# Second attention phase: part of the copying of transposed probabilities out of PSUM moved from the scalar engine to the vector engine

A Trainium2 kernel in raw Bass, reviewed for correctness before it was run.

## The reference

~~~python
import numpy as np
import jax
import jax.numpy as jnp
def _softmax(x, axis=-1):
    return jax.nn.softmax(x, axis=axis)
def _gelu(x):
    return jax.nn.gelu(x, approximate=True)
def _silu(x):
    return jax.nn.silu(x)
def _sigmoid(x):
    return jax.nn.sigmoid(x)
def _layernorm(x, axis=-1, eps=1e-05):
    m = jnp.mean(x, axis=axis, keepdims=True)
    v = jnp.var(x, axis=axis, keepdims=True)
    return (x - m) / jnp.sqrt(v + eps)
def _scatter_add(tgt, idx, src, axis=0):
    return tgt.at[idx].add(src)
def _segment_sum(src, seg, n):
    return jax.ops.segment_sum(src, seg, n)
kernel_name = 'mk_gnn_ffn_d1_gnn_r8_1f9429'
def setup_inputs(seed: int=0):
    np.random.seed(seed)
    _w = jnp.asarray
    def _rec_inputs():
        import jax
        import jax.numpy as jnp
        _gk = jax.random.key(seed)
        x = -8.776e-05 + 1 * jax.random.normal(jax.random.fold_in(_gk, 1), (2500, 256), jnp.float32)
        _s = jax.random.randint(jax.random.fold_in(_gk, 2), (20000,), 0, 2500, jnp.int32)
        _d = jax.random.randint(jax.random.fold_in(_gk, 3), (20000,), 0, 2500, jnp.int32)
        _loop = jnp.arange(2500, dtype=jnp.int32)
        src = jnp.concatenate([_s, _d, _loop])
        dst = jnp.concatenate([_d, _s, _loop])
        _o = jnp.argsort(dst, stable=True)
        src = src[_o]
        dst = dst[_o]
        return (x, src, dst)
    x, src, dst = _rec_inputs()
    def _L0_gnn_setup():
        import jax, jax.numpy as jnp
        import numpy as np
        N = 2500
        E = 40000
        IN = 256
        H = 4
        C = 64
        D = H * C
        LN_EPS = 1e-05
        key = jax.random.key(seed)
        ks = jax.random.split(key, 8)
        w = lambda k, sh: jax.random.normal(k, sh, jnp.float32) * 0.05
        return {'x': jax.random.normal(ks[0], (N, IN), jnp.float32), 'edge_index': jax.random.randint(ks[1], (2, E), 0, N, dtype=jnp.int32), 'Wq': w(ks[2], (IN, D)), 'bq': jnp.zeros((D,), jnp.float32), 'Wk': w(ks[3], (IN, D)), 'bk': jnp.zeros((D,), jnp.float32), 'Wv': w(ks[4], (IN, D)), 'bv': jnp.zeros((D,), jnp.float32), 'Wskip': w(ks[5], (IN, D)), 'bskip': jnp.zeros((D,), jnp.float32), 'gamma': jnp.ones((D,), jnp.float32), 'beta_ln': jnp.zeros((D,), jnp.float32)}
    _L0_gnn_all = _L0_gnn_setup()
    _L0_gnn_in = {k: v for k, v in _L0_gnn_all.items() if k in ('Wq', 'bq', 'Wk', 'bk', 'Wv', 'bv', 'Wskip', 'bskip', 'gamma', 'beta_ln')}
    del _L0_gnn_all
    def _L0_ffn_setup():
        import jax, jax.numpy as jnp
        import numpy as np
        B, N, D = (16, 512, 256)
        NUM_EXPERTS, TOP_K, HEADS = (4, 2, 4)
        N_EDGES = 131072
        LN_EPS = 1e-05
        def _layernorm(x, g, b):
            mu = x.mean(-1, keepdims=True)
            var = ((x - mu) ** 2).mean(-1, keepdims=True)
            return (x - mu) * jax.lax.rsqrt(var + LN_EPS) * g + b
        def _forward(x, edge_index, W_gat, att_src, att_dst, b_gat, ln_gamma, ln_beta, W1, b1, W2, b2):
            Bc, Nc, Dc = x.shape
            M = Bc * Nc
            x_flat = x.reshape(M, Dc)
            h = (x_flat @ W_gat).reshape(M, HEADS, NUM_EXPERTS)
            loops = jnp.arange(M, dtype=edge_index.dtype)
            src = jnp.concatenate([edge_index[0], loops])
            dst = jnp.concatenate([edge_index[1], loops])
            a_src = (h * att_src).sum(-1)
            a_dst = (h * att_dst).sum(-1)
            e = jax.nn.leaky_relu(a_src[src] + a_dst[dst], negative_slope=0.2)
            e_max = jax.ops.segment_max(e, dst, num_segments=M)
            ee = jnp.exp(e - e_max[dst])
            denom = jax.ops.segment_sum(ee, dst, num_segments=M)
            alpha = ee / (denom[dst] + 1e-16)
            msg = h[src] * alpha[:, :, None]
            agg = jax.ops.segment_sum(msg, dst, num_segments=M).reshape(M, HEADS * NUM_EXPERTS) + b_gat
            scores = _layernorm(agg, ln_gamma, ln_beta).reshape(M, HEADS, NUM_EXPERTS).mean(1)
            scores = scores.reshape(Bc, Nc, NUM_EXPERTS)
            topk_s, topk_i = jax.lax.top_k(scores, TOP_K)
            w = jax.nn.softmax(topk_s, axis=-1)
            out = jnp.zeros_like(x)
            for ei in range(NUM_EXPERTS):
                g = jnp.where(topk_i == ei, w, 0.0).sum(-1)
                hh = jax.nn.gelu(x @ W1[ei] + b1[ei], approximate=False)
                out = out + g[..., None] * (hh @ W2[ei] + b2[ei])
            return out
        key = jax.random.key(seed)
        ks = jax.random.split(key, 8)
        s = 0.05
        return {'x': jax.random.normal(ks[0], (B, N, D), jnp.float32), 'W_gat': jax.random.normal(ks[1], (D, HEADS * NUM_EXPERTS), jnp.float32) * s, 'att_src': jax.random.normal(ks[2], (HEADS, NUM_EXPERTS), jnp.float32) * s, 'att_dst': jax.random.normal(ks[3], (HEADS, NUM_EXPERTS), jnp.float32) * s, 'b_gat': jnp.zeros((HEADS * NUM_EXPERTS,), jnp.float32), 'ln_gamma': jnp.ones((HEADS * NUM_EXPERTS,), jnp.float32), 'ln_beta': jnp.zeros((HEADS * NUM_EXPERTS,), jnp.float32), 'W1': jax.random.normal(ks[4], (NUM_EXPERTS, D, 2 * D), jnp.float32) * s, 'b1': jnp.zeros((NUM_EXPERTS, 2 * D), jnp.float32), 'W2': jax.random.normal(ks[5], (NUM_EXPERTS, 2 * D, D), jnp.float32) * s, 'b2': jnp.zeros((NUM_EXPERTS, D), jnp.float32), 'edge_index': jax.random.randint(ks[6], (2, N_EDGES), 0, B * N, jnp.int32)}
    _L0_ffn_all = _L0_ffn_setup()
    _L0_ffn_in = {k: v for k, v in _L0_ffn_all.items() if k in ('W_gat', 'att_src', 'att_dst', 'b_gat', 'ln_gamma', 'ln_beta', 'W1', 'b1', 'W2', 'b2', 'edge_index')}
    del _L0_ffn_all
    return {'x': x, 'src': src, 'dst': dst, 'L0_gnn_Wq': _L0_gnn_in['Wq'], 'L0_gnn_bq': _L0_gnn_in['bq'], 'L0_gnn_Wk': _L0_gnn_in['Wk'], 'L0_gnn_bk': _L0_gnn_in['bk'], 'L0_gnn_Wv': _L0_gnn_in['Wv'], 'L0_gnn_bv': _L0_gnn_in['bv'], 'L0_gnn_Wskip': _L0_gnn_in['Wskip'], 'L0_gnn_bskip': _L0_gnn_in['bskip'], 'L0_gnn_gamma': _L0_gnn_in['gamma'], 'L0_gnn_beta_ln': _L0_gnn_in['beta_ln'], 'L0_ffn_W_gat': _L0_ffn_in['W_gat'], 'L0_ffn_att_src': _L0_ffn_in['att_src'], 'L0_ffn_att_dst': _L0_ffn_in['att_dst'], 'L0_ffn_b_gat': _L0_ffn_in['b_gat'], 'L0_ffn_ln_gamma': _L0_ffn_in['ln_gamma'], 'L0_ffn_ln_beta': _L0_ffn_in['ln_beta'], 'L0_ffn_W1': _L0_ffn_in['W1'], 'L0_ffn_b1': _L0_ffn_in['b1'], 'L0_ffn_W2': _L0_ffn_in['W2'], 'L0_ffn_b2': _L0_ffn_in['b2'], 'L0_ffn_edge_index': _L0_ffn_in['edge_index']}
def reference(x, src, dst, L0_gnn_Wq, L0_gnn_bq, L0_gnn_Wk, L0_gnn_bk, L0_gnn_Wv, L0_gnn_bv, L0_gnn_Wskip, L0_gnn_bskip, L0_gnn_gamma, L0_gnn_beta_ln, L0_ffn_W_gat, L0_ffn_att_src, L0_ffn_att_dst, L0_ffn_b_gat, L0_ffn_ln_gamma, L0_ffn_ln_beta, L0_ffn_W1, L0_ffn_b1, L0_ffn_W2, L0_ffn_b2, L0_ffn_edge_index):
    import jax
    import jax.numpy as jnp
    def _L0_gnn_ref(x, edge_index, Wq, bq, Wk, bk, Wv, bv, Wskip, bskip, gamma, beta_ln):
        import jax, jax.numpy as jnp
        import numpy as np
        N = 2500
        E = 40000
        IN = 256
        H = 4
        C = 64
        D = H * C
        LN_EPS = 1e-05
        src = edge_index[0]
        dst = edge_index[1]
        q = (x @ Wq + bq).reshape(N, H, C)
        k = (x @ Wk + bk).reshape(N, H, C)
        v = (x @ Wv + bv).reshape(N, H, C)
        scale = 1.0 / jnp.sqrt(jnp.float32(C))
        alpha = jnp.einsum('ehc,ehc->eh', q[dst], k[src]) * scale
        m = jax.ops.segment_max(alpha, dst, num_segments=N)
        m = jnp.where(jnp.isfinite(m), m, 0.0)
        a = jnp.exp(alpha - m[dst])
        denom = jax.ops.segment_sum(a, dst, num_segments=N)
        a = a / (denom[dst] + 1e-16)
        msg = a[:, :, None] * v[src]
        agg = jax.ops.segment_sum(msg, dst, num_segments=N)
        out = agg.reshape(N, D) + (x @ Wskip + bskip)
        out = jax.nn.gelu(out, approximate=False)
        mu = jnp.mean(out, axis=-1, keepdims=True)
        var = jnp.var(out, axis=-1, keepdims=True)
        out = (out - mu) * jax.lax.rsqrt(var + LN_EPS) * gamma + beta_ln
        return out
    def _L0_ffn_ref(x, W_gat, att_src, att_dst, b_gat, ln_gamma, ln_beta, W1, b1, W2, b2, edge_index):
        import jax, jax.numpy as jnp
        import numpy as np
        B, N, D = (16, 512, 256)
        NUM_EXPERTS, TOP_K, HEADS = (4, 2, 4)
        N_EDGES = 131072
        LN_EPS = 1e-05
        def _layernorm(x, g, b):
            mu = x.mean(-1, keepdims=True)
            var = ((x - mu) ** 2).mean(-1, keepdims=True)
            return (x - mu) * jax.lax.rsqrt(var + LN_EPS) * g + b
        def _forward(x, edge_index, W_gat, att_src, att_dst, b_gat, ln_gamma, ln_beta, W1, b1, W2, b2):
            Bc, Nc, Dc = x.shape
            M = Bc * Nc
            x_flat = x.reshape(M, Dc)
            h = (x_flat @ W_gat).reshape(M, HEADS, NUM_EXPERTS)
            loops = jnp.arange(M, dtype=edge_index.dtype)
            src = jnp.concatenate([edge_index[0], loops])
            dst = jnp.concatenate([edge_index[1], loops])
            a_src = (h * att_src).sum(-1)
            a_dst = (h * att_dst).sum(-1)
            e = jax.nn.leaky_relu(a_src[src] + a_dst[dst], negative_slope=0.2)
            e_max = jax.ops.segment_max(e, dst, num_segments=M)
            ee = jnp.exp(e - e_max[dst])
            denom = jax.ops.segment_sum(ee, dst, num_segments=M)
            alpha = ee / (denom[dst] + 1e-16)
            msg = h[src] * alpha[:, :, None]
            agg = jax.ops.segment_sum(msg, dst, num_segments=M).reshape(M, HEADS * NUM_EXPERTS) + b_gat
            scores = _layernorm(agg, ln_gamma, ln_beta).reshape(M, HEADS, NUM_EXPERTS).mean(1)
            scores = scores.reshape(Bc, Nc, NUM_EXPERTS)
            topk_s, topk_i = jax.lax.top_k(scores, TOP_K)
            w = jax.nn.softmax(topk_s, axis=-1)
            out = jnp.zeros_like(x)
            for ei in range(NUM_EXPERTS):
                g = jnp.where(topk_i == ei, w, 0.0).sum(-1)
                hh = jax.nn.gelu(x @ W1[ei] + b1[ei], approximate=False)
                out = out + g[..., None] * (hh @ W2[ei] + b2[ei])
            return out
        return _forward(x, edge_index, W_gat, att_src, att_dst, b_gat, ln_gamma, ln_beta, W1, b1, W2, b2)
    edge_index = jnp.stack([src, dst])
    x = x + _L0_gnn_ref(_layernorm(x, axis=-1), edge_index, L0_gnn_Wq, L0_gnn_bq, L0_gnn_Wk, L0_gnn_bk, L0_gnn_Wv, L0_gnn_bv, L0_gnn_Wskip, L0_gnn_bskip, L0_gnn_gamma, L0_gnn_beta_ln)
    x = x + _L0_ffn_ref(_layernorm(x, axis=-1)[None], L0_ffn_W_gat, L0_ffn_att_src, L0_ffn_att_dst, L0_ffn_b_gat, L0_ffn_ln_gamma, L0_ffn_ln_beta, L0_ffn_W1, L0_ffn_b1, L0_ffn_W2, L0_ffn_b2, L0_ffn_edge_index)[0]
    return x
_drawn_inputs = setup_inputs
def setup_inputs(seed=0):
    import zlib
    import numpy as np
    out = dict(_drawn_inputs(seed))
    spreads = {'L0_gnn_bq': (0.0, 0.383),
     'L0_gnn_bk': (0.0, 0.8),
     'L0_gnn_bv': (0.0, 0.1),
     'L0_gnn_bskip': (0.0, 0.1),
     'L0_gnn_gamma': (1.0, 0.2),
     'L0_gnn_beta_ln': (0.0, 0.1),
     'L0_ffn_b_gat': (0.0, 0.1),
     'L0_ffn_ln_gamma': (1.0, 0.2),
     'L0_ffn_ln_beta': (0.0, 0.1),
     'L0_ffn_b1': (0.0, 0.1),
     'L0_ffn_b2': (0.0, 0.1)}
    factors = {'L0_ffn_att_src': 2.897, 'L0_ffn_att_dst': 4.455}
    for name, (base, spread) in spreads.items():
        noise = np.random.default_rng([zlib.crc32(name.encode()), seed]).standard_normal(out[name].shape)
        drawn = base * np.exp(spread * noise) if base else spread * noise
        out[name] = jnp.asarray(drawn.astype(out[name].dtype))
    for name, factor in factors.items():
        out[name] = (out[name] * factor).astype(out[name].dtype)
    return out
~~~

## The kernel before

This version passed the check below.

Parts that the change does not touch are left out, as marked.

~~~python
from contextlib import ExitStack
import concourse.bass as bass
from concourse import mybir
from concourse.alu_op_type import AluOpType as ALU
F32 = mybir.dt.float32
BF16 = mybir.dt.bfloat16
I32 = mybir.dt.int32
U32 = mybir.dt.uint32
ACT = mybir.ActivationFunctionType
AX_X = mybir.AxisListType.X
ds = bass.ds
N = 2500
D = 256
H = 4
C = D // H
T = 125
NT = N // T
SEG = 500
NSEG = N // SEG
TPS = SEG // T
KC = D // 128
NEXP = 4
F = 512
FC = F // 128
LN_EPS = 1e-5
NEG = -1e30
NEG_FLOOR = -1e20
QSCALE = C ** -0.5
W = 2
PA, PB = 125, 128
EA, EB = 42500, 131072
LA, LB = W * PA, W * PB
GPA, GPB = 10, 8
CA, CB = W * GPA, W * GPB
NBA, NBB = EA // (LA * GPA), EB // (LB * GPB)
EARLIER = 4096.0
DUMMY = N * N
ROWS = N + 1
IN_FLIGHT = 4
SLICES = 80
SLICE = -(-ROWS * N // (SLICES * 128))
CELLS = SLICES * 128 * SLICE
FULL = T // 16 * 16
RING_A = 2
RING_B = 3
EARLY_B = NBB - RING_B * NT
assert RING_A == 2 and NBA % 2 == 1 and RING_B <= EARLY_B and GPA % 2 == 0 and GPB % 2 == 0
SLOPE = 0.2
SEG_ORDER = [1, 2, 3, 4, 0]
def build(nc, x, src_a, dst_a, Wq, bq, Wk, bk, Wv, bv, Wskip, bskip, gamma, beta, Wgat, att_src, att_dst,
          b_gat, g_gamma, g_beta, W1, b1, W2, b2, edge_index, out):
    ctx = ExitStack()
    with ctx:
        def sb(name, shape, dt=F32):
            return ctx.enter_context(nc.sbuf_tensor(name, shape, dt))
        def sem(name):
            return ctx.enter_context(nc.semaphore(name))
        tables_a = [nc.dram_tensor(f"table_a{i}", [CELLS, 1], F32).ap() for i in range(2)]
        tables_b = [nc.dram_tensor(f"table_b{i}", [CELLS, 1], F32).ap() for i in range(2)]
        keys_a = nc.dram_tensor("keys_a", [EA], F32).ap()
        keys_b = nc.dram_tensor("keys_b", [EB], F32).ap()
        s_rows = nc.dram_tensor("s_rows", [H, NT, T], F32).ap()
        ident = sb("ident", [128, 128])
        ones_row = sb("ones_row", [1, 128])
        spare_a = sb("spare_a", [128, CA])
        spare_b = sb("spare_b", [128, CB])
        order_a = sb("order_a", [128, W, LB], BF16)
        order_b = sb("order_b", [128, W, LB], BF16)
        eps = sb("eps", [128, 1])
        tiny = sb("tiny", [128, 1])
        KA = sb("KA", [128, NBA * CA])
        KB = sb("KB", [128, NBB * CB])
        keyrow_b = sb("keyrow_b", [128, RING_B, GPB * LB])
        weight_a = sb("weight_a", [128, RING_A, CA])
        weight_b = sb("weight_b", [128, RING_B, CB])
        cell_a = sb("cell_a", [128, RING_A, CA], U32)
        cell_b = sb("cell_b", [128, RING_B, CB], U32)
        shift = sb("shift", [128, CA])
        moved = sb("moved", [128, CA])
        X = sb("X", [128, NT, D])
        QK = sb("QK", [128, 2 * KC * N])
        VS = sb("VS", [128, 2 * NT * D])
        qT = QK[:, 0:KC * N].rearrange("p (k n) -> p k n", k=KC)
        kT = QK[:, KC * N:2 * KC * N].rearrange("p (k n) -> p k n", k=KC)
        S_all = QK[:, 0:H * N].rearrange("p (h n) -> p h n", h=H)
        V = VS[:, 0:NT * D].rearrange("p (t d) -> p t d", t=NT)
        SK = VS[:, NT * D:2 * NT * D].rearrange("p (t d) -> p t d", t=NT)
        S_slope = VS[:, 0:H * N].rearrange("p (h n) -> p h n", h=H)
        w1_sb = VS[:, 0:NEXP * KC * F].rearrange("p (e k f) -> p e k f", e=NEXP, k=KC)
        b2_sb = VS[:, 2 * NT * D - NEXP * D:2 * NT * D].rearrange("p (e d) -> p e d", e=NEXP)
        w2_sb = VS[:, NEXP * KC * F:NEXP * KC * F + NEXP * FC * D].rearrange("p (e k d) -> p e k d", e=NEXP, k=FC)
        bvs = sb("bvs", [1, 2 * D])
        bqk = sb("bqk", [128, 2, KC])
        wg_sb = sb("wg_sb", [128, KC, 16])
        rows_ln = sb("rows_ln", [128, 2, D])
        att = sb("att", [128, 2, 16])
        gat_rows = sb("gat_rows", [128, 3, 16])
        b1_sb = sb("b1_sb", [128, NEXP, FC])
        counts = sb("counts", [128, N])
        more_low = sb("more_low", [128, N // 2])
        mask = sb("mask", [128, N], BF16)
        lnc = sb("lnc", [128, N])
        L = [sb(f"L{i}", [128, N]) for i in range(2)]
        PT = sb("PT", [128, 4, SEG])
        qz = sb("qz", [128, H, T])
        oT = sb("oT", [128, H, T])
        y = sb("y", [128, D])
        z = sb("z", [128, D])
        xn = sb("xn", [128, D])
        xt = sb("xt", [128, KC, T])
        equal = sb("equal", [128, 4, LB], BF16)
        HV = sb("HV", [128, NT, 16])
        prod = sb("prod", [128, 2, 16])
        s_all = sb("s_all", [128, H, NT])
        t_all = sb("t_all", [128, NT, H])
        stats = sb("stats", [128, 6])
        mv = sb("mv", [128, NT, 2])
        rs = sb("rs", [128, NT])
        nmr = sb("nmr", [128, NT])
        sm = sb("sm", [128, 8])
        mx = sb("mx", [128, H])
        nm = sb("nm", [128, H])
        den = sb("den", [128, 2, H])
        rden = sb("rden", [128, H])
        agg = sb("agg", [128, NT, 16])
        gate = sb("gate", [128, NT, NEXP])
        sT = xn[0:H * NT, 0:T]
        S = ctx.enter_context(nc.psum_tensor("S", [128, NSEG, 512], F32))
        TP = [ctx.enter_context(nc.psum_tensor(f"TP{i}", [128, 512], F32)) for i in range(2)]
        O = ctx.enter_context(nc.psum_tensor("O", [128, 512], F32))
        wqk = L[0][:, 1024:2048].rearrange("p (w k n) -> p w k n", w=2, k=KC)
        wvs = L[1][:, 1024:2048].rearrange("p (k n) -> p k n", k=KC)
        ints = [L[0][:, 0:1024].bitcast(I32), L[1][:, 0:1024].bitcast(I32)]
        rowkey = [counts[:, 0:1024], lnc[:, 0:1024]]
# ... lines 135 to 141 left out
        LB4 = [L[0], L[1], spare_rows[:, 0:N], spare_rows[:, N:2 * N]]
        zeros = PT[:, :, :].rearrange("p a b -> p (a b)")
        QA = EA // 500
        const_ready = sem("const_ready")
# ... lines 146 to 176 left out
        def attention_sems(g):
            names = ["half_loaded", "counts_loaded", "added", "mask_ready", "ln_ready", "lnc_ready", "vs", "qk_done", "masked",
                     "nm_ready", "exp_done", "turned", "kept", "av_done", "o_kept", "qz_ready",
                     "epi1", "y_ready", "gelu_done", "var_ready", "dev_done", "xn2_ready", "epi2", "xt2_ready",
                     "epi3", "h_kept", "agg_read", "summed", "x2_ready"]
# ... lines 182 to 184 left out
        PARTS = {id(a): [(0, NSEG)], id(b): [(0, 2), (2, NSEG)]}
# ... lines 186 to 205 left out
        CONSTANTS = 13
# ... lines 207 to 214 left out
        GROUP = 16 * W
        HALF_A, HALF_B = GROUP * GPA // 2, GROUP * GPB // 2
        LANDED_A = [(NBA + 1) * HALF_A, (NBA - 1) * HALF_A]
        LANDED_B = NBB * HALF_B
        @block.sync
        def _(sp):
# ... lines 221 to 312 left out
            G = GPB // 2
# ... lines 314 to 422 left out
        def turn_and_sum(pe, sems, tiles, v, vpar, h, src_tile, M, first, o_free):
            parts = PARTS[id(sems)]
            n = NSEG * v
            def turn(s):
                for i, (s0, _) in enumerate(parts):
                    if s == s0:
                        pe.wait_ge(sems["exp_done"], len(parts) * v + i + 1)
                if not (first and s < 2):
                    pe.wait_ge(sems["kept"], n + s - 1)
                for j in range(TPS):
                    last = pe.transpose(TP[(vpar * NSEG + s) % 2][0:T, j * T:(j + 1) * T],
                                        tiles[vpar % len(tiles)][0:T, (TPS * s + j) * T:(TPS * s + j + 1) * T],
                                        ident[0:T, 0:T])
                last.then_inc(sems["turned"], 1)
            def sums(s):
                pe.wait_ge(sems["kept"], n + s + 1)
                if s == 0 and o_free is not None:
                    pe.wait_ge(sems["o_kept"], o_free)
                for j in range(TPS):
                    k = TPS * s + j
                    last = pe.matmul(O[0:M, h * T:(h + 1) * T], src_tile(k, h),
                                     PT[0:T, (vpar * NSEG + s) % 4, j * T:(j + 1) * T],
                                     start=(k == 0), stop=(k == NT - 1))
                last.then_inc(sems["av_done"], 1)
            turn(0)
            turn(1)
            for s in range(NSEG):
                sums(s)
                if s + 2 < NSEG:
                    turn(s + 2)
        def keep_turned(act, sems, v, vpar, first, segs=range(NSEG)):
            for s in segs:
                n = NSEG * v + s
                act.wait_ge(sems["turned"], n + 1)
                if not (first and s < 4):
                    act.wait_ge(sems["av_done"], n - 3)
                act.activation(PT[0:T, (vpar * NSEG + s) % 4, :], TP[(vpar * NSEG + s) % 2][0:T, 0:SEG],
                               ACT.Copy).then_inc(sems["kept"], 1)
        def exps(act, sems, tiles, u, h, i=0):
            s0, s1 = PARTS[id(sems)][i]
            if i == 0:
                act.wait_ge(sems["nm_ready"], u + 1)
            tile = tiles[h % len(tiles)][0:T, s0 * SEG:s1 * SEG]
            act.activation(tile, tile, ACT.Exp, bias=nm[0:T, h:h + 1],
                           accum_out=den[0:T, i, h:h + 1]).then_inc(sems["exp_done"], 1)
        @block.tensor
        def _(pe):
# ... lines 470 to 480 left out
            def project(t, first):
# ... lines 482 to 484 left out
                for k in range(KC):
                    last = pe.transpose(TP[0][:, k * T:(k + 1) * T], xn[0:T, k * 128:(k + 1) * 128],
                                        ident[0:T, 0:T])
                last.then_inc(xn_turned, 1)
# ... lines 489 to 505 left out
            def logits(t, h, wait_masked, lent):
# ... lines 507 to 510 left out
                for n, s in enumerate(SEG_ORDER):
                    if s == 0 and lent is not None:
                        pe.wait_ge(*lent)
                    last = pe.matmul(S[0:T, s, 0:SEG], qz[:, h, :], kT[:, h // 2, s * SEG:(s + 1) * SEG],
                                     start=True, stop=True)
                last.then_inc(a["qk_done"], 1)
# ... lines 517 to 584 left out
            def experts(t, first):
                pe.wait_ge(e_xn, t + 1)
                for k in range(KC):
                    last = pe.transpose(TP[0][:, k * T:(k + 1) * T], xn[0:T, k * 128:(k + 1) * 128],
                                        ident[0:T, 0:T])
                last.then_inc(e_turned, 1)
# ... lines 591 to 616 left out
        def _(act):
# ... lines 618 to 639 left out
            def project(t, first):
# ... lines 641 to 649 left out
                if not first:
                    act.wait_ge(proj_done, 2 * t)
                act.activation(xt[:], TP[0][:, 0:KC * T].rearrange("p (k n) -> p k n", k=KC), ACT.Copy).then_inc(xt_ready, 1)
                clear_part(2)
                act.wait_ge(proj_done, 2 * t + 1)
# ... lines 655 to 657 left out
                        last = act.activation(dst_ap[:, m, ds(t * T, T)], S[:, 3, (w * KC + m) * T:(w * KC + m + 1) * T],
                                              ACT.Identity, bias=bqk[:, w, m:m + 1], scale=sc)
                        if w + m < 2:
                            clear_part(4 + 2 * w + m)
                last.then_inc(proj_kept, 1)
                act.wait_ge(proj_done, 2 * t + 2)
                clear_part(7)
                act.activation(VS[0:T].rearrange("p (w t d) -> p w t d", w=2, t=NT)[:, :, ds(t, 1), :]
                               .rearrange("p w t d -> p w (t d)"),
                               S[0:T, 4, :].rearrange("p (w d) -> p w d", w=2), ACT.Copy).then_inc(proj_kept, 1)
            project(0, True)
            with act.Fori(1, NT) as t:
                project(t, False)
            def copy_q(t, h, wait):
                r = (h % 2) * C
                if wait:
                    act.wait_ge(a["qk_done"], H * (t - 1) + h + 1)
                act.activation(qz[r:r + C, h, :], qT[r:r + C, h // 2, ds(t * T, T)], ACT.Copy, scale=QSCALE)\
                   .then_inc(a["qz_ready"], 1)
            def keep_sums(v, h, wait):
                act.wait_ge(a["av_done"], NSEG * (v + 1))
                if wait is not None:
                    act.wait_ge(a["epi1"], wait)
                act.activation(oT[0:C, h, :], O[0:C, h * T:(h + 1) * T], ACT.Copy).then_inc(a["o_kept"], 1)
            def logs(sems, t):
                act.wait_ge(sems["mask_ready"], t + 1)
                act.activation(counts[0:T], counts[0:T], ACT.Ln, bias=tiny[0:T]).then_inc(sems["ln_ready"], 1)
            def turn_copy(t):
                act.wait_ge(a["epi2"], t + 1)
                act.activation(xt[:], S[:, 0, 0:KC * T].rearrange("p (k n) -> p k n", k=KC), ACT.Copy)\
                   .then_inc(a["xt2_ready"], 1)
            def gelu_of(t):
                act.wait_ge(a["y_ready"], t + 1)
                act.activation(y[0:T], y[0:T], ACT.Gelu).then_inc(a["gelu_done"], 1)
                deviation(t, 0)
            def deviation(t, i):
                act.wait_ge(a["var_ready"], 2 * t + 1 + i)
                act.activation(sm[0:T, 2 + 4 * i:3 + 4 * i], sm[0:T, 1 + 4 * i:2 + 4 * i], ACT.Sqrt, bias=eps[0:T])\
                   .then_inc(a["dev_done"], 1)
            def tile_a(t, first, last):
                for h in range(H):
                    if not (first and h == 0):
                        keep_turned(act, a, H * t + h - 1, h + 3, first and h == 1)
                    if h == 2 and not first:
                        deviation(t - 1, 1)
                    second = isinstance(t, int) and t == 1
                    if h == 0 and not first:
                        keep_sums(H * t - 1, H - 1, None if second else t - 1)
                    exps(act, a, L, H * t + h, h)
                    if h > 0:
                        keep_sums(H * t + h - 1, h - 1, None if first else t)
                    if not last:
                        copy_q(t + 1, h, True)
                    if h == 2 and not first:
                        turn_copy(t - 1)
                    if h == 2 and not last:
                        logs(a, t + 1)
                    if h == 1 and not first:
                        gelu_of(t - 1)
            act.wait_ge(qz_zeroed, 1)
            act.wait_ge(zero_b, 2 * 16 * SLICES)
            act.wait_ge(proj_kept, 2 * NT)
            for h in range(H):
                copy_q(0, h, False)
            logs(a, 0)
            tile_a(0, True, False)
            tile_a(1, False, False)
            with act.Fori(2, NT - 1) as t:
                tile_a(t, False, False)
            tile_a(NT - 1, False, True)
            keep_turned(act, a, H * NT - 1, 3, False)
            keep_sums(H * NT - 1, 3, NT - 1)
            gelu_of(NT - 1)
            deviation(NT - 1, 1)
            turn_copy(NT - 1)
            act.wait_ge(s_turned, 1)
            act.activation(sT[0:H * NT, :], S[0:H * NT, 0, 0:T], ACT.Copy).then_inc(s_kept, 1)
            def keep_sums_b(t, first):
                act.wait_ge(b["av_done"], NSEG * H * (t + 1))
                if not first:
                    act.wait_ge(b["epi1"], t)
                act.activation(oT[0:NEXP], O[0:NEXP, 0:SEG].rearrange("p (h n) -> p h n", h=H), ACT.Copy)\
                   .then_inc(b["o_kept"], 1)
            def tile_b(t, first, last):
                for h in range(H):
                    if not (first and h == 0):
                        keep_turned(act, b, H * t + h - 1, h + 3, first and h == 1, range(0, 2))
                    exps(act, b, LB4, H * t + h, h)
                    if not (first and h == 0):
                        keep_turned(act, b, H * t + h - 1, h + 3, first and h == 1, range(2, NSEG))
                    exps(act, b, LB4, H * t + h, h, 1)
                    if h == 0 and not first:
                        keep_sums_b(t - 1, isinstance(t, int) and t == 1)
                    if h == 1 and not last:
                        logs(b, t + 1)
            act.wait_ge(a["epi1"], NT)
            act.wait_ge(s_loaded, 16)
            act.wait_ge(a["av_done"], NSEG * H * NT)
            act.wait_ge(a["y_ready"], NT)
            for h in range(2, H):
                act.activation(S_slope[0:T, h, :], S_all[0:T, h, :], ACT.Copy, scale=SLOPE).then_inc(s_scaled, 1)
            logs(b, 0)
            tile_b(0, True, False)
            tile_b(1, False, False)
            with act.Fori(2, NT - 1) as t:
                tile_b(t, False, False)
            tile_b(NT - 1, False, True)
            keep_turned(act, b, H * NT - 1, 3, False)
            keep_sums_b(NT - 1, False)
            act.wait_ge(gvar, 1)
            act.activation(nmr[0:T], nmr[0:T], ACT.Sqrt, bias=eps[0:T]).then_inc(gdev, 1)
            act.wait_ge(gmax, 1)
            act.activation(gate[0:T], gate[0:T], ACT.Exp).then_inc(gexp, 1)
            def experts(t, first):
                act.wait_ge(e_turned, t + 1)
                if not first:
                    act.wait_ge(e_hid, NEXP * t)
                act.activation(xt[:], TP[0][:, 0:KC * T].rearrange("p (k n) -> p k n", k=KC), ACT.Copy).then_inc(e_xt, 1)
                for e in range(NEXP):
                    act.wait_ge(e_hid, NEXP * t + e + 1)
                    if not (first and e < 2):
                        act.wait_ge(e_out, NEXP * t + e - 1)
                    for f in range(FC):
                        last = act.activation(hid[:, e % 2, f, 0:T], S[:, 1 + e % 2, f * T:(f + 1) * T], ACT.Gelu,
                                              bias=b1_sb[:, e, f:f + 1])
                    last.then_inc(e_act, 1)
            experts(0, True)
            with act.Fori(1, NT) as t:
                experts(t, False)
        @block.vector
        def _(v):
            steps = {}
            def step(ins, s=vstep):
                steps[id(s)] = steps.get(id(s), 0) + 1
                ins.then_inc(s, 1)
                v.wait_ge(s, steps[id(s)])
            v.wait_ge(const_ready, CONSTANTS)
            def make_keys(i, dst_i, src_i, P, width):
                key, tmp = rowkey[i][0:P, 0:width], rowtmp[i][0:P, 0:width]
                step(v.tensor_scalar(tmp, dst_i, float(N), None, ALU.min), keystep)
                step(v.tensor_scalar(key, src_i, float(N - 1), None, ALU.min), keystep)
                step(v.scalar_tensor_tensor(key, tmp, float(N), key, ALU.mult, ALU.add), keystep)
                spare = dummyrow[0:P, 0:width]
                outside = out_of_range[0:P, 0:width]
                step(v.tensor_scalar(outside, tmp, float(N), None, ALU.is_ge), keystep)
                step(v.tensor_tensor(tmp, spare, key, ALU.subtract), keystep)
                step(v.tensor_tensor(tmp, tmp, outside, ALU.mult), keystep)
                v.tensor_tensor(key, key, tmp, ALU.add).then_inc(rowkeys_ready, 1)
                v.wait_ge(rowkeys_ready, i + 1)
            v.wait_ge(ea_loaded, 32)
            make_keys(0, ints[0][0:QA, 0:500], ints[0][0:QA, 512:1012], QA, 500)
            v.wait_ge(eb_loaded, 32)
            make_keys(1, ints[1][:, :], QK[:, 0:1024].bitcast(I32), 128, 1024)
            def compare(batch, rows, K, order, spare, P, groups, loaded, loaded_by, stepper, cells, weights, done,
                        landed, before):
                v.wait_ge(loaded, loaded_by)
                for s, value in landed:
                    v.wait_ge(s, value)
                for s, value in before:
                    v.wait_ge(s, value)
                n, width = W * groups, W * P
                for c in range(n):
                    g = c // W
                    if c >= 4:
                        v.wait_ge(stepper, batch * (n + 2) + c - 3)
                    v.scalar_tensor_tensor(equal[0:P, c % 4, 0:width], rows[0:P, g * width:(g + 1) * width],
                                           K[0:P, ds(batch * n + c, 1)], order[0:P, c % W, 0:width],
                                           ALU.is_equal, ALU.mult, accum_out=weights[0:P, c:c + 1])\
                     .then_inc(stepper, 1)
                v.wait_ge(stepper, batch * (n + 2) + n)
                v.tensor_tensor(shift[0:P, 0:n], spare[0:P], K[0:P, ds(batch * n, n)], ALU.subtract).then_inc(stepper, 1)
# ... lines 829 to 876 left out
            def row_max(sems, u, t, tile_L, h, in0, warm, close_last):
                wait_apart(v, sems["lnc_ready"], t + 1)
                v.tensor_tensor_reduce(out=tile_L[0:T].rearrange("p (s n) -> p s n", s=NSEG), in0=in0,
                                       in1=lnc[0:T].rearrange("p (s n) -> p s n", s=NSEG), scale=1.0, scalar=NEG,
                                       op0=ALU.add, op1=ALU.max, accum_out=mx[0:T, h:h + 1]).then_inc(sems["masked"], 1)
                if close_last:
# ... lines 883 to 888 left out
            LINKS = 8
# ... lines 890 to 912 left out
                link(v.bn_stats(stats[0:T], xrow))
                v.bn_aggr(sm[0:T, 4:6], stats[0:T]).then_inc(a["var_ready"], 1)
                assert n[0] == LINKS - 1
            def norm_a(t):
                xrow = X[0:T, ds(t, 1), :].rearrange("p a d -> p (a d)")
                v.wait_ge(a["dev_done"], 2 * t + 2)
                v.reciprocal(sm[0:T, 7:8], sm[0:T, 6:7]).then_inc(a["vs"], 1)
                wait_apart(v, a["vs"], LINKS * t + LINKS)
                v.tensor_copy(rs[0:T, ds(t, 1)], sm[0:T, 7:8])
                v.tensor_copy(mv[0:T, ds(t, 1), 0:1].rearrange("p a b -> p (a b)"), sm[0:T, 4:5])
                v.tensor_scalar(xn[0:T], xrow, sm[0:T, 4:5], sm[0:T, 7:8], ALU.subtract, ALU.mult)\
                 .then_inc(a["xn2_ready"], 1)
            def keep_h(t):
                v.wait_ge(a["epi3"], t + 1)
                hrow = HV[0:T, ds(t, 1), :].rearrange("p a d -> p (a d)")
                v.tensor_copy(hrow, S[0:T, 0, 0:16])
                for i in range(2):
                    last = v.tensor_tensor(prod[0:T, i], S[0:T, 0, 0:16], att[0:T, i], ALU.mult)
                last.then_inc(b["x2_ready"], 1)
                v.wait_ge(b["x2_ready"], t + 1)
                v.tensor_reduce(s_all[0:T, :, ds(t, 1)].rearrange("p h a -> p (h a)"),
                                prod[0:T, 0].rearrange("p (h e) -> p h e", h=H), AX_X, ALU.add)
                v.tensor_reduce(t_all[0:T, ds(t, 1), :].rearrange("p a h -> p (a h)"),
                                prod[0:T, 1].rearrange("p (h e) -> p h e", h=H), AX_X, ALU.add).then_inc(a["h_kept"], 1)
            def denominators(sems, t, pair=None):
                heads, n = (slice(0, H), 2 * t) if pair is None else (slice(2 * pair, 2 * pair + 2), 4 * t + 2 * pair)
                parts = len(PARTS[id(sems)])
                v.wait_ge(sems["exp_done"], parts * (H * t + heads.stop))
                if parts == 1:
                    v.tensor_scalar(rden[0:T, heads], den[0:T, 0, heads], 1e-16, None, ALU.add).then_inc(sems["summed"], 1)
                else:
                    v.scalar_tensor_tensor(rden[0:T, heads], den[0:T, 0, heads], 1e-16, den[0:T, 1, heads],
                                           ALU.add, ALU.add).then_inc(sems["summed"], 1)
                v.wait_ge(sems["summed"], n + 1)
                v.reciprocal(rden[0:T, heads], rden[0:T, heads]).then_inc(sems["summed"], 1)
                v.wait_ge(sems["summed"], n + 2)
            PLACES = {0: (0,), 1: (1,), 2: (), 3: (2,)}
            def tile_a(t, first, last):
                for h in range(H):
                    u = H * t + h
                    if h == 1 and not first:
                        divide_a(t - 1)
                    v.wait_ge(a["qk_done"], u + 1)
                    if not (first and h < 2):
                        v.wait_ge(a["turned"], NSEG * (u - 1))
                    row_max(a, u, t, L[h % 2], h, S[0:T, :, 0:SEG], not first, h == 0 and not first)
                    if h == 2 and not first:
                        norm_a(t - 1)
                    if h == 2 and not last:
                        mask_of(a, t + 1, False)
                    if h == 3 and not last:
                        v.wait_ge(a["masked"], u + 1)
                        lnc_of(a, t + 1)
                    if first and h == 0:
                        for n in range(RING_B, EARLY_B):
                            compare_late(n, n % RING_B, n // RING_B)
                    for j in PLACES[h]:
                        m = EARLY_B + j
                        compare_late(RING_B * t + m, m % RING_B, t + m // RING_B)
                    if h == 1 and not first:
                        finish_a(t - 1)
                if not first:
                    keep_h(t - 1)
            mask_of(a, 0, True)
            lnc_of(a, 0)
            tile_a(0, True, False)
            with v.Fori(1, NT - 1) as t:
                tile_a(t, False, False)
            tile_a(NT - 1, False, True)
            denominators(a, NT - 1)
            divide_a(NT - 1)
            finish_a(NT - 1)
            norm_a(NT - 1)
            keep_h(NT - 1)
            def diagonal(t):
                v.wait_ge(b["counts_loaded"], 32 * (t + 1))
                block_t = counts[0:T, ds(t * T, T)]
                v.tensor_tensor(block_t, block_t, ident[0:T, 0:T], ALU.add).then_inc(b["y_ready"], 1)
                v.wait_ge(b["y_ready"], t + 1)
            def read_sums(t):
                v.wait_ge(b["epi1"], t + 1)
                for h in range(H):
                    last = v.tensor_scalar(agg[0:T, ds(t, 1), h * NEXP:(h + 1) * NEXP].rearrange("p a e -> p (a e)"),
                                           S[0:T, 1, h * NEXP:(h + 1) * NEXP], rden[0:T, h:h + 1], None, ALU.mult)
                last.then_inc(b["agg_read"], 1)
            def tile_b(t, first, last):
                for h in range(H):
                    u = H * t + h
                    e = LB4[h][0:T]
                    if not first:
                        v.wait_ge(b["turned"], NSEG * (u - H + 1))
                    v.scalar_tensor_tensor(e, S_all[0:T, h, :],
                                           t_all[0:T, ds(t, 1), h:h + 1].rearrange("p a b -> p (a b)"),
                                           S_slope[0:T, h, :], ALU.add, ALU.max).then_inc(b["vs"], 1)
                    v.wait_ge(b["vs"], u + 1)
                    row_max(b, u, t, LB4[h], h, e.rearrange("p (s n) -> p s n", s=NSEG), not first, False)
                    if h == 1 and not first:
                        denominators(b, t - 1, 1)
                    if h == 1 and not last:
                        diagonal(t + 1)
                        mask_of(b, t + 1, False)
                    if h == 3 and not last:
                        v.wait_ge(b["masked"], u + 1)
                        lnc_of(b, t + 1)
                    if h == 2 and not first:
                        read_sums(t - 1)
                    if h == 3:
                        denominators(b, t, 0)
            v.wait_ge(a["h_kept"], NT)
            v.tensor_scalar(t_all[0:T], t_all[0:T], 1.0 - SLOPE, None, ALU.mult).then_inc(s_scaled, 1)
            v.wait_ge(s_loaded, 16)
            v.wait_ge(a["av_done"], NSEG * H * NT)
            for h in range(2):
                v.tensor_scalar(S_slope[0:T, h, :], S_all[0:T, h, :], SLOPE, None, ALU.mult).then_inc(s_scaled, 1)
            diagonal(0)
            mask_of(b, 0, True)
            lnc_of(b, 0)
            v.wait_ge(s_scaled, H + 1)
            tile_b(0, True, False)
            with v.Fori(1, NT - 1) as t:
                tile_b(t, False, False)
            tile_b(NT - 1, False, True)
            denominators(b, NT - 1, 1)
            read_sums(NT - 1)
            v.wait_ge(b["agg_read"], NT)
            def over_tiles(row16):
                return row16.rearrange("p (a n) -> p a n", a=1).broadcast_to([T, NT, 16])
            def over_cols(col, n):
                return col.rearrange("p (t a) -> p t a", a=1).broadcast_to([T, NT, n])
            G = agg[0:T]
            big = L[0][0:T, 0:NT * 16].rearrange("p (t n) -> p t n", t=NT)
            mean = L[0][0:T, 400:400 + NT]
            step(v.tensor_tensor(G, G, over_tiles(gat_rows[0:T, 0]), ALU.add), gstep)
            step(v.tensor_reduce(mean, G, AX_X, ALU.add), gstep)
            step(v.tensor_scalar(mean, mean, 1.0 / 16, None, ALU.mult), gstep)
            step(v.tensor_tensor(G, G, over_cols(mean, 16), ALU.subtract), gstep)
            step(v.tensor_tensor(big, G, G, ALU.mult), gstep)
            var = L[0][0:T, 500:500 + NT]
            step(v.tensor_reduce(var, big, AX_X, ALU.add), gstep)
            v.tensor_scalar(nmr[0:T], var, 1.0 / 16, None, ALU.mult).then_inc(gvar, 1)
            v.wait_ge(gdev, 1)
            step(v.reciprocal(var, nmr[0:T]), gstep)
            step(v.tensor_tensor(G, G, over_cols(var, 16), ALU.mult), gstep)
            step(v.tensor_tensor(G, G, over_tiles(gat_rows[0:T, 1]), ALU.mult), gstep)
            step(v.tensor_tensor(G, G, over_tiles(gat_rows[0:T, 2]), ALU.add), gstep)
            score = L[0][0:T, 700:700 + NT * NEXP].rearrange("p (t e) -> p t e", t=NT)
            step(v.tensor_reduce(score, G.rearrange("p t (h e) -> p t e h", h=H), AX_X, ALU.add), gstep)
            step(v.tensor_scalar(score, score, 1.0 / H, None, ALU.mult), gstep)
            rank = L[0][0:T, 800:800 + NT * NEXP].rearrange("p (t e) -> p t e", t=NT)
            beats = L[0][0:T, 900:900 + NT * NEXP].rearrange("p (t e) -> p t e", t=NT)
            step(v.memset(rank, 0.0), gstep)
            for e in range(NEXP):
                other = score[:, :, e:e + 1]
                step(v.tensor_tensor(beats, other.broadcast_to([T, NT, NEXP]), score, ALU.is_gt), gstep)
                step(v.tensor_tensor(rank, rank, beats, ALU.add), gstep)
                if e + 1 < NEXP:
                    n_after = NEXP - e - 1
                    step(v.tensor_tensor(beats[:, :, 0:n_after], other.broadcast_to([T, NT, n_after]),
                                         score[:, :, e + 1:], ALU.is_equal), gstep)
                    step(v.tensor_tensor(rank[:, :, e + 1:], rank[:, :, e + 1:], beats[:, :, 0:n_after], ALU.add), gstep)
            best = L[0][0:T, 1000:1000 + NT]
            step(v.tensor_reduce(best, score, AX_X, ALU.max), gstep)
            v.tensor_tensor(gate[0:T], score, over_cols(best, NEXP), ALU.subtract).then_inc(gmax, 1)
            v.wait_ge(gexp, 1)
            step(v.tensor_scalar(rank, rank, 2.0, None, ALU.is_lt), gstep)
            step(v.tensor_tensor(gate[0:T], gate[0:T], rank, ALU.mult), gstep)
            step(v.tensor_reduce(best, gate[0:T], AX_X, ALU.add), gstep)
            step(v.reciprocal(best, best), gstep)
            step(v.tensor_tensor(gate[0:T], gate[0:T], over_cols(best, NEXP), ALU.mult), gstep)
            def norm_again(t):
                xrow = X[0:T, ds(t, 1), :].rearrange("p a d -> p (a d)")
                v.tensor_scalar(xn[0:T], xrow, mv[0:T, ds(t, 1), 0:1].rearrange("p a b -> p (a b)"),
                                rs[0:T, ds(t, 1)], ALU.subtract, ALU.mult).then_inc(e_xn, 1)
            def experts(t, first, last):
                xrow = X[0:T, ds(t, 1), :].rearrange("p a d -> p (a d)")
                for e in range(NEXP):
                    n = 2 * (NEXP * t + e)
                    if e == 1 and not last:
                        v.wait_ge(e_turned, t + 1)
                        norm_again(t + 1)
                    v.wait_ge(e_out, NEXP * t + e + 1)
                    if not (first and e == 0):
                        v.wait_ge(e_step, n)
                    if e == 0 and not first:
                        v.wait_ge(stored, 16 * t)
                    v.tensor_tensor(z[0:T], S[0:T, 3 + e % 2, 0:D], b2_sb[0:T, e], ALU.add).then_inc(e_step, 1)
                    v.wait_ge(e_step, n + 1)
# ... lines 1100 to 1106 left out
_ORDER = ["x", "src", "dst", "L0_gnn_Wq", "L0_gnn_bq", "L0_gnn_Wk", "L0_gnn_bk", "L0_gnn_Wv", "L0_gnn_bv",
# ... lines 1108 to 1110 left out
def kernel(**inputs):
# ... lines 1112 to 1116 left out
    for name in _ORDER:
        arr = np.ascontiguousarray(inputs[name])
        arrays[f"in_{name}"] = arr
        args.append(nc.dram_tensor(f"in_{name}", arr.shape, mybir.dt.from_np(arr.dtype), kind="ExternalInput").ap())
    out = nc.dram_tensor("out_0", (N, D), F32, kind="ExternalOutput").ap()
# ... lines 1122 to 1125 left out
~~~

## The change

In the second graph-attention phase the scalar engine runs the exponentials and also copies every transposed segment from the `TP` banks into the `PT` ring. The change takes the first two segments of one head per tile (`SHARED_HEAD = 1`) off the scalar engine and gives them to the vector engine through `keep_first`. The same slots, the same `turned` and `av_done` waits and the same `kept` count are used, so the tensor engine's code stays as it is. The aim is a shorter scalar-engine span per tile.

~~~diff
--- before.py
+++ after.py
@@ -45,8 +45,9 @@
 RING_B = 3
 EARLY_B = NBB - RING_B * NT
 assert RING_A == 2 and NBA % 2 == 1 and RING_B <= EARLY_B and GPA % 2 == 0 and GPB % 2 == 0
 SLOPE = 0.2
+SHARED_HEAD = 1
 SEG_ORDER = [1, 2, 3, 4, 0]
 def build(nc, x, src_a, dst_a, Wq, bq, Wk, bk, Wv, bv, Wskip, bskip, gamma, beta, Wgat, att_src, att_dst,
           b_gat, g_gamma, g_beta, W1, b1, W2, b2, edge_index, out):
     ctx = ExitStack()
@@ -739,9 +740,9 @@
                 act.activation(oT[0:NEXP], O[0:NEXP, 0:SEG].rearrange("p (h n) -> p h n", h=H), ACT.Copy)\
                    .then_inc(b["o_kept"], 1)
             def tile_b(t, first, last):
                 for h in range(H):
-                    if not (first and h == 0):
+                    if not (first and h == 0) and h - 1 != SHARED_HEAD:
                         keep_turned(act, b, H * t + h - 1, h + 3, first and h == 1, range(0, 2))
                     exps(act, b, LB4, H * t + h, h)
                     if not (first and h == 0):
                         keep_turned(act, b, H * t + h - 1, h + 3, first and h == 1, range(2, NSEG))
@@ -994,8 +995,15 @@
                 for h in range(H):
                     last = v.tensor_scalar(agg[0:T, ds(t, 1), h * NEXP:(h + 1) * NEXP].rearrange("p a e -> p (a e)"),
                                            S[0:T, 1, h * NEXP:(h + 1) * NEXP], rden[0:T, h:h + 1], None, ALU.mult)
                 last.then_inc(b["agg_read"], 1)
+            def keep_first(t):
+                n = NSEG * (H * t + SHARED_HEAD)
+                for s in range(2):
+                    v.wait_ge(b["turned"], n + s + 1)
+                    v.wait_ge(b["av_done"], n + s - 3)
+                    k = SHARED_HEAD * NSEG + s
+                    v.tensor_copy(PT[0:T, k % 4, :], TP[k % 2][0:T, 0:SEG]).then_inc(b["kept"], 1)
             def tile_b(t, first, last):
                 for h in range(H):
                     u = H * t + h
                     e = LB4[h][0:T]
@@ -1010,8 +1018,10 @@
                         denominators(b, t - 1, 1)
                     if h == 1 and not last:
                         diagonal(t + 1)
                         mask_of(b, t + 1, False)
+                    if h == 3:
+                        keep_first(t)
                     if h == 3 and not last:
                         v.wait_ge(b["masked"], u + 1)
                         lnc_of(b, t + 1)
                     if h == 2 and not first:
~~~

## The check

The check is the build for the chip, then a run in the instruction-level simulator with its race detector on. The run must end, and the outputs must be finite and agree with the reference within bounds. The ways it can end:

A. it passes
B. a data race: two accesses to the same memory (SBUF, PSUM or DRAM) that nothing orders, a PSUM bank conflict among them
C. a semaphore race: a wait that different increments can meet, or an increment or clear that is not ordered with a wait and can change what the wait sees
D. deadlock or hang: instructions wait on each other for ever, whether the build finds the cycle, the simulator stops, or the run times out
E. NaN or inf turns up in an output or on the way
F. wrong values: finite, but they differ from the reference by more than the check allows
G. a read of memory that was never written or still holds another tile's data, or an access out of bounds
H. the build refuses the kernel: no space, an operand or instruction that the hardware rules do not allow, or a check of the builder such as low-precision accumulation
I. the chip stops the program with an error

## The review, before the run

The change gives `b["kept"]` a second producer while the tensor engine still reads it as a running count, so that semaphore comes first. Let n = 5·(4t+1) for head 1 of tile t.

**Totals of `kept`.** Scalar skips two copies per tile, through `h - 1 != SHARED_HEAD` at h = 2. Vector adds two at h == 3 on every trip, first and last included. Each head still gives five increments, so the totals agree.

**Edges of the head.** `turn(0)` of head 1 follows `sums(4)` of head 0 in tensor program order, and that waits for `kept` ≥ n. Vector waits for `turned` ≥ n+1, so its first increment follows every earlier one. Head 2's copies come after `sums(4)` of head 1, which waits for n+5. Both edges are closed.

**Inside the head.** The tensor order is turn(0), turn(1), sums(0), turn(2), sums(1), turn(3), and so on.
- `sums(0)` and `turn(2)` wait for `kept` ≥ n+1. Only vector's segment 0 can supply that, because scalar's first copy needs `turned` ≥ n+3.
- `turn(2)` then raises `turned` to n+3. It needs only n+1 of `kept`, so vector's segment 1 may still be in flight.
- Scalar's segment 2 waits for `turned` ≥ n+3 and for `av_done` ≥ n−1. Neither depends on vector's segment 1. The earlier `exps` for head 2 needs only `nm_ready`, which vector posted before `keep_first`.
- So vector's segment 1 increment and scalar's segment 2 increment are unordered, and either can lift `kept` from n+1 to n+2.
- `sums(1)` does `pe.wait_ge(sems["kept"], n + s + 1)`, which is n+2, and `turn(3)` waits for the same n+2.

If scalar's increment arrives first, `sums(1)` reads a `PT` slot that vector is still writing. `turn(3)` then writes the `TP` bank that vector is still reading. Typical timing favours vector: its second copy can start at once, while scalar needs four matmuls, four transposes and its own copy. That is timing and not ordering. Before the change all five increments came from one in-order queue, so a count identified a segment. Now it does not.

**Slots and banks.** Vector uses k = 5+s, so `PT` slot (1+s)%4 and `TP` (1+s)%2. Scalar would have used vpar = 5, index 25+s, which has the same residues. These match. While vector copies segment 1 and scalar copies segment 2, they read different `TP` tensors in separate banks.

**Reuse of `PT`.** Vector waits for `av_done` ≥ n+s−3, so the matmuls that read the slot four segments earlier are done. At t = 0 this gives 2 and 3, which head 0 supplies. Safe.

**Deadlock.** `keep_first` follows `row_max` for h = 3, which depends on the previous tile's `turned`. Scalar can reach head 1's exponentials without anything later from vector. `lnc_of` waits for a log that scalar issues at h == 1. The remaining doubt is `read_sums(t - 1)` at h == 2, which waits for `epi1`. If the tensor engine ran that epilogue after head 1's sums, there would be a cycle. That code is not shown; an epilogue before or just after head 0 is more natural.

**Operands and numerics.** The source is PSUM fp32 and the destination SBUF fp32, 125 partitions by 500 columns within one bank. A vector copy from PSUM is legal and keeps the values. No unwritten bytes are read in the intended order.

**Least trust:** the wait for n+2 in `sums(1)` and `turn(3)`, which two engines can satisfy. A separate semaphore for vector's copies would close it, as would making scalar wait for vector's second copy before segment 2.

Chances: A 8%, B 8%, C 76%, D 5%, E 0.5%, F 1%, G 0.5%, H 0.5%, I 0.5%.

Forecast: C.

## The result

The version failed with a semaphore race.

~~~text
SemaphoreRace: Activation (I-3933) increments semaphore 184:kept_b from 7 to 8 and is not ordered after PE (I-2326)'s wait for it >= 7, which can be met by DVE (I-6349) (incremented it to 7) and also by this update: on hardware the wait may pass after either.
~~~

## The repair

A later version passed the same check. Against the failing version:

~~~diff
--- before.py
+++ after.py
@@ -739,18 +739,20 @@
                     act.wait_ge(b["epi1"], t)
                 act.activation(oT[0:NEXP], O[0:NEXP, 0:SEG].rearrange("p (h n) -> p h n", h=H), ACT.Copy)\
                    .then_inc(b["o_kept"], 1)
             def tile_b(t, first, last):
                 for h in range(H):
                     if not (first and h == 0) and h - 1 != SHARED_HEAD:
                         keep_turned(act, b, H * t + h - 1, h + 3, first and h == 1, range(0, 2))
                     exps(act, b, LB4, H * t + h, h)
                     if not (first and h == 0):
+                        if h - 1 == SHARED_HEAD:
+                            act.wait_ge(b["kept"], NSEG * (H * t + h - 1) + 2)
                         keep_turned(act, b, H * t + h - 1, h + 3, first and h == 1, range(2, NSEG))
                     exps(act, b, LB4, H * t + h, h, 1)
                     if h == 0 and not first:
                         keep_sums_b(t - 1, isinstance(t, int) and t == 1)
                     if h == 1 and not last:
                         logs(b, t + 1)
             act.wait_ge(a["epi1"], NT)
             act.wait_ge(s_loaded, 16)
             act.wait_ge(a["av_done"], NSEG * H * NT)
~~~

## Why

**The fault.** The change lets two engines increment `b["kept"]` while the tensor engine still reads it as a count of segments copied in order. Two lines cause it together. In `keep_first` the vector engine does `v.tensor_copy(PT[0:T, k % 4, :], TP[k % 2][0:T, 0:SEG]).then_inc(b["kept"], 1)` for segments 0 and 1 of head 1. In `tile_b` the scalar engine skips those two and, after the first exponentials of head 2, copies segments 2 to 4. Nothing makes scalar's segment 2 wait for vector's segment 1.

**The numbers.** A wait for 7 belongs to tile 0, where n = 5·(4·0+1) = 5.
- Head 0 leaves `kept` at 5, and vector's segment 0 raises it to 6.
- `sums(0)` and `turn(2)` each wait for 6, so both may go. `turn(2)` raises `turned` to 8.
- Scalar's segment 2 now has `turned` ≥ 8. It also needs `av_done` ≥ 4, which head 0 supplied. It may therefore increment `kept` while vector's segment 1 is still in flight.
- `sums(1)` waits for n + 1 + 1 = 7, and `turn(3)` waits for n + 3 − 1 = 7.

In the simulated run vector came first: DVE took the count to 7, then Activation took it "from 7 to 8". The tool reports that the wait for 7 "can be met by DVE (I-6349) (incremented it to 7) and also by this update". The message does not tell which of the two waits for 7, in `sums(1)` or in `turn(3)`, is I-2326.

Had scalar come first, 7 would have meant that segments 0 and 2 were copied. `sums(1)` could then read `PT` slot 2 and `turn(3)` could write `TP[0]`, with vector's copy from that bank into that slot not yet finished.

**The repair.** It adds `if h - 1 == SHARED_HEAD:` and `act.wait_ge(b["kept"], NSEG * (H * t + h - 1) + 2)` before scalar's segments 2 to 4. At h = 2 the value is n + 2, which is 7 for tile 0. Only vector's two copies can raise the count from n to n + 2, since scalar's own increments for this head come after the new wait in scalar's queue. So n+1 and n+2 are vector's and n+3 to n+5 are scalar's, in one order.

The new wait does not place scalar's increment after the tensor engine's wait. It places it after vector's increment to 7. A wait for 7 that passes at 8 is then harmless, because segment 1 has already been copied. The later version passed the check, so that order was enough for the check.

This cures the fault and does not merely silence the check, since the copies themselves are now ordered. The diff contains only these two added lines, and both belong to the cure.

**Not settled.** No run shows scalar's increment arriving first, so neither its likelihood nor a wrong output has been seen. A separate semaphore for vector's copies would also tell the two producers apart; not run.

## On a chip

It could do harm on a chip: the tool says "on hardware the wait may pass after either", and by the code an early pass lets `sums(1)` read an unfinished `PT` slot and `turn(3)` write `TP[0]` while vector reads it. The Trainium skill's page "PSUM — Partial Sum Buffer" says that a TensorE write and a VectorE read on one bank and quadrant at once raise a collision error and can return wrong data. Nothing shown measures how often scalar would win; that vector would usually win is an estimate from the code.

## The review in hindsight

The review was right in cause and in letter. The deciding step was to follow the count inside the head instead of stopping at totals and head edges, which both balance: "So vector's segment 1 increment and scalar's segment 2 increment are unordered, and either can lift `kept` from n+1 to n+2." With n = 5 that is the wait for 7 in the tool's message.

It reached this by asking what scalar's segment 2 really needs. `turned` ≥ n+3 comes from `turn(2)`, which needs only n+1 of `kept`.

It also refused to take likely timing for order: "That is timing and not ordering." The run did have vector first, and the check still refused it. The second of its two proposed repairs, "making scalar wait for vector's second copy before segment 2", is what the later version does.

## What to carry to other kernels

When part of a loop's work moves to another engine, check every semaphore that now has two producers. Equal totals are not enough: a count shows that a particular item is done only if the count cannot be reached without that item's increment.

For each wait value, list which increments could be the one that reaches it, and look for a wait that orders them. If there is none, one repair, used here, is to make the later producer wait for the earlier producer's last increment; check then which increments can meet that new wait and that it closes no cycle.
